# A change to a kernel

A Trainium2 kernel in Tile for eight cores. Each change is traced through the code before it is run; then its result is given, and at the end why.

## The inputs

From the reference program:

~~~python
kernel_name = 'mk_conv_attn_hybrid_d2_conv_nchw256_bb8e4e'
~~~

The reference program's inputs, by name, type and shape, before any split over the cores:

~~~text
x: bfloat16 [8, 256, 64, 64]
L0_conv_W_reduce: bfloat16 [64, 256]
L0_conv_W_proj: bfloat16 [256, 64]
L1_attn_W_qkv: bfloat16 [256, 384]
L1_attn_W_out: bfloat16 [128, 256]
L1_attn_b_out: bfloat16 [256]
L1_ffn_gate_w: bfloat16 [256, 8]
L1_ffn_gate_b: bfloat16 [8]
L1_ffn_w1: bfloat16 [8, 256, 1024]
L1_ffn_b1: bfloat16 [8, 1024]
L1_ffn_w2: bfloat16 [8, 1024, 256]
L1_ffn_b2: bfloat16 [8, 256]
~~~

## The kernel

This version passes the check below. Parts that the changes do not touch are left out, as marked.

~~~python
from contextlib import ExitStack
import numpy as np
import ml_dtypes
from concourse import mybir
import concourse.bass as bass
from concourse.bass_types import dram_disjoint_views
from concourse.libnrt import PhysicalAddress, get_dma_mask_from_physical, logical_to_physical_core_id
F32 = mybir.dt.float32
BF = mybir.dt.bfloat16
I32 = mybir.dt.int32
U32 = mybir.dt.uint32
ACT = mybir.ActivationFunctionType
ALU = mybir.AluOpType
AX = mybir.AxisListType.X
ET = mybir.EngineType
bf16 = ml_dtypes.bfloat16
SEGS = [(0, 4), (4, 8), (12, 8), (20, 8), (28, 4)]
NSEG = len(SEGS)
CH = 512
NSLOT = 1024 + CH
CAPT = 5120.0
def input_shard_spec():
    return {"x": (("core_a", "core_b", "hbm"), None, None, None)}
# ... lines 24 to 41 left out
def _npad():
    rot = (np.arange(4096) + 64) % 4096
    y, x = rot // 64, rot % 64
    ny = np.minimum(y + 3, 63) - np.maximum(y - 3, 0) + 1
    nx = np.minimum(x + 3, 63) - np.maximum(x - 3, 0) + 1
    return (49 - ny * nx).astype(np.float32).reshape(32, 128).T.copy()
def kernel(tc, ins, outs):
    nc = tc.nc
    PE, V, S, G = nc.tensor, nc.vector, nc.scalar, nc.gpsimd
# ... lines 51 to 68 left out
    xd = [nc.dram_tensor(f"xd{s}", (128 * n, 256), BF) for s, (_, n) in enumerate(SEGS)]
    yd = [nc.dram_tensor(f"yd{s}", (128 * n, 256), BF) for s, (_, n) in enumerate(SEGS)]
    S.preload_act_table_set("natural_log_exp_and_others")
    with tc.sbuf_pool(name="const", bufs=1) as cp, tc.sbuf_pool(name="small", bufs=2) as sp:
        PS = {}
        def psf(shape, name):
            t = PS["p"].tile([128, 512], F32, name=name, tag="ps")
            return t
        def psb(name):
            t = PS["p"].tile([128, 1024], BF, name=name, tag="ps")
            return t
        cb = cp.tile([128, 384], BF, name="cb")
        cf = cp.tile([128, 256], F32, name="cf")
        nc.sync.dma_start(out=cb[:], in_=cb_d[:, :])
        ident, tri, ones = cb[:, 0:128], cb[:, 128:256], cb[:, 256:384]
        npad, bmask, emc = cf[:, 0:32], cf[:, 32:160], cf[:, 160:168]
        mk = cp.tile([128, 8], F32, name="mk")
        x1t = cp.tile([128, 32, 256], BF, name="x1t")
        w1s = cp.tile([128, 8, 2, 1024], BF, name="w1s")
        w2s = cp.tile([128, 8, 8, 256], BF, name="w2s")
        b1s = cp.tile([128, 64], F32, name="b1s")
        b2s = cp.tile([128, 16], F32, name="b2s")
        bo = cp.tile([128, 256], BF, name="bo")
        bog = cp.tile([128, 8], F32, name="bog")
        sumg = cp.tile([128, 8], F32, name="sumg")
        gb = cp.tile([128, 8], BF, name="gb")
        G1 = cp.tile([128, 32, 8], F32, name="G1")
        LG = cp.tile([128, 32, 8], F32, name="LG")
        oh = cp.tile([128, 32, 8], BF, name="oh")
        prb = cp.tile([128, 32], F32, name="prb")
        posn = cp.tile([128, 32], F32, name="posn")
        scl = cp.tile([128, 32], F32, name="scl")
        rstd1 = cp.tile([128, 32], F32, name="rstd1")
        mv2 = cp.tile([128, 32, 2], F32, name="mv2")
        rstd2 = cp.tile([128, 32], F32, name="rstd2")
        nmr = cp.tile([128, 32], F32, name="nmr")
        eps5 = cp.tile([128, 1], F32, name="eps5")
        V.memset(eps5[:], 1e-5)
        segc = cp.tile([128, NSEG, 8], F32, name="segc")
        slot = cp.tile([128, 32], U32, name="slot")
        ireg = cp.tile([1, NSEG, 20], I32, name="ireg")
        Mb = cp.tile([128, 2, 264], BF, name="Mb")
        flag = cp.tile([1, 8], I32, name="flag")
        nz = cp.tile([128, 2, 256], BF, name="nz")
        nm = cp.tile([128, 256], mybir.dt.uint16, name="nm")
        with tc.sbuf_pool(name="xp", bufs=1) as xp:
            x1c = xp.tile([128, 2, 4096], BF, name="x1c")
            xn2 = None
            with tc.sbuf_pool(name="ab", bufs=1) as ap, tc.sbuf_pool(name="pt", bufs=9) as ptp, \
                    tc.sbuf_pool(name="w", bufs=2) as wp, tc.psum_pool(name="ps", bufs=8) as pp:
                PS["p"] = pp
                xe = ap.tile([128, 2, 4160], BF, name="xe")
                xh = [x[0, h * 128:(h + 1) * 128].rearrange("c h w -> c (h w)") for h in range(2)]
                wr = ap.tile([64, 256], BF, name="wr")
                wpj = ap.tile([128, 2, 64], BF, name="wpj")
                KA = ap.tile([105, 4096], BF, name="KA")
                QA = ap.tile([105, 4096], BF, name="QA")
                wqkv = ap.tile([128, 2, 384], BF, name="wqkv")
                wout = ap.tile([128, 264], BF, name="wout")
                gw = ap.tile([128, 2, 9], BF, name="gw")
                boc = ap.tile([128, 2], BF, name="boc")
                b1r = ap.tile([64, 128], BF, name="b1r")
                b2r = ap.tile([16, 128], BF, name="b2r")
# ... lines 132 to 149 left out
                for h in range(2):
                    nc.sync.dma_start(out=xe[:, h, 4096:4160], in_=xh[h][:, 0:64])
                nc.sync.dma_start(out=mk[:], in_=mk_d[bass.ds(pid, 1), :, :].rearrange("o p e -> (o p) e"))
                wrT = ap.tile([128, 2, 64], BF, name="wrT")
                t = psb("tw")
# ... lines 155 to 157 left out
                Vt = ap.tile([128, 32, 65], BF, name="Vt")
                V.memset(Vt[:, :, 64:65], 1.0)
                em = ap.tile([128, 32], F32, name="em")
                pad = ap.tile([128, 32], F32, name="pad")
                G.memset(em[:], 0.0)
                crs = [ap.tile([128, 4, 128], BF, name=f"cr{i}") for i in range(2)]
                for i in range(2):
                    G.memset(crs[i][:], 0.0)
                PT = {}
                PTe = [ap.tile([128, 512], BF, name=f"pte{i}") for i in range(2)]
                kv = ap.tile([128, 32, 257], BF, name="kv")
                G.memset(kv[:, :, 256:257], 1.0)
                rmx = ap.tile([128, 4, 128], BF, name="rmx")
                FN = {}
                def feat(g):
# ... lines 173 to 181 left out
                    sq = wp.tile([128, 8, 64], F32, name="sq")
                    S.activation(out=sq[:], in_=t[:].rearrange("p (i r) -> p i r", i=8), func=ACT.Square)
                    ss = sp.tile([128, 8], F32, name="ss")
                    V.tensor_reduce(out=ss[:], in_=sq[:], axis=AX, op=ALU.add)
                    sc = sp.tile([128, 8], F32, name="sc")
# ... lines 187 to 189 left out
                    fn = ap.tile([128, 8, 65], BF, name=f"fn{g}")
                    mm = sp.tile([128, 8], F32, name="mm")
# ... lines 192 to 215 left out
                def s_chunk(i):
# ... lines 217 to 221 left out
                    p = PTe[i] if i < 2 else ptp.tile([128, 512], BF, name="pt")
# ... lines 223 to 232 left out
                def st_s(c):
                    for i in range(0 if c == 0 else 4 * c + 2, min(32, 4 * c + 6)):
                        s_chunk(i)
                def st_pv(c):
# ... lines 237 to 245 left out
                    den = sp.tile([128, 4], F32, name="den")
# ... lines 247 to 251 left out
                CT = {}
                XQ = {}
                def st_ct(c):
                    t = psb("crT")
                    for a in range(4):
                        PE.transpose(t[:, a * 128:(a + 1) * 128], crs[c % 2][:, a, :], ident)
                    corrT = wp.tile([128, 512], BF, name="corrT")
                    S.copy(corrT[:], t[:, 0:512])
                    CT[c] = corrT
                def st_x1(c):
# ... lines 262 to 270 left out
                    xq = wp.tile([128, 2, 512], BF, name="xsq")
                    G.tensor_tensor(out=xq[:], in0=x1c[:, :, cs], in1=x1c[:, :, cs], op=ALU.mult)
                    XQ[c] = xq
                def st_tm(c):
# ... lines 275 to 290 left out
                    mean = sp.tile([128, 4], F32, name="mean1")
                    var = sp.tile([128, 4], F32, name="var1")
# ... lines 293 to 318 left out
                wpT = ap.tile([128, 256], BF, name="wpT")
                wqT = ap.tile([128, 256], BF, name="wqT")
                wkv = ap.tile([128, 2, 256], BF, name="wkv")
                woT = ap.tile([128, 2, 128], BF, name="woT")
                bob = ap.tile([128, 2, 128], BF, name="bob")
                def prep1():
                    G.memset(wpT[64:128, :], 0.0)
                    t = psb("tw")
                    for h in range(2):
                        PE.transpose(t[0:64, h * 128:h * 128 + 128], wpj[:, h, :], ident)
                    V.tensor_copy(wpT[0:64, :], t[0:64, 0:256])
                def prep2():
# ... lines 331 to 338 left out
                    qm = sp.tile([128, 1], F32, name="qm")
# ... lines 340 to 391 left out
                for e in range(8):
# ... lines 393 to 395 left out
                    nc.sync.dma_start(out=w2s[:, e], in_=ins["L1_ffn_w2"][e].rearrange("(t p) d -> p t d", p=128))
                V.tensor_tensor(out=rmx[:, 0:2], in0=rmx[:, 0:2], in1=rmx[:, 2:4], op=ALU.max)
                V.tensor_tensor(out=rmx[:, 0], in0=rmx[:, 0], in1=rmx[:, 1], op=ALU.max)
                t = psb("rT")
                PE.transpose(t[:, 0:128], rmx[:, 0], ident)
                mx = sp.tile([128, 1], F32, name="mx")
                V.tensor_reduce(out=mx[:], in_=t[:, 0:128], axis=AX, op=ALU.max)
                dg = ap.tile([128, 128], BF, name="dg")
                V.tensor_scalar(out=dg[:], in0=ident, scalar1=mx[:], scalar2=None, op0=ALU.mult)
                t = psf(None, "mb")
                PE.matmul(t[:, 0:128], ones, dg[:], start=True, stop=True)
                mxb = ap.tile([128, 128], BF, name="mxb")
                V.tensor_copy(mxb[:], t[:, 0:128])
                cx = psf(None, "ctx")
                for c in range(8):
                    js = slice(4 * c, 4 * c + 4)
                    ek = ptp.tile([128, 4, 128], BF, name="pt")
                    V.tensor_tensor(out=ek[:], in0=kv[:, js, 0:128], in1=mxb[:].unsqueeze(1).to_broadcast([128, 4, 128]), op=ALU.subtract)
                    S.activation(out=ek[:], in_=ek[:], func=ACT.Exp)
                    for a in range(4):
                        j = 4 * c + a
                        PE.matmul(cx[:, 0:129], ek[:, a, :], kv[:, j, 128:257], start=(j == 0), stop=(j == 31))
                rec = sp.tile([128, 1], F32, name="rec")
                V.reciprocal(out=rec[:], in_=cx[:, 128:129])
                V.tensor_scalar(out=rec[:], in0=rec[:], scalar1=float(32 ** -0.5), scalar2=None, op0=ALU.mult)
                Bm = ap.tile([128, 128], BF, name="Bm")
                V.scalar_tensor_tensor(out=Bm[:], in0=cx[:, 0:128], scalar=rec[:], in1=bmask, op0=ALU.mult, op1=ALU.mult)
                t = psf(None, "t2")
                PE.matmul(t[:, 0:256], Bm[:], wqT[:], start=True, stop=True)
                T2 = ap.tile([128, 256], BF, name="T2")
                V.tensor_copy(T2[:], t[:, 0:256])
                for h in range(2):
                    t = psf(None, "M")
                    PE.matmul(t[:, 0:264], T2[:, h * 128:(h + 1) * 128], wout[:], start=True, stop=True)
                    V.tensor_copy(Mb[:, h, :], t[:, 0:264])
            pin = tc.keep_in_program_order
            with tc.sbuf_pool(name="ff", bufs=1) as fp, tc.sbuf_pool(name="hp", bufs=2) as hp, \
                    tc.sbuf_pool(name="hmp", bufs=3) as hmp, \
                    tc.psum_pool(name="ps2", bufs=3) as pp2, tc.psum_pool(name="psh", bufs=3) as pph, \
                    tc.psum_pool(name="psy", bufs=2) as ppy:
                PS["p"] = pp2
                xTs = [fp.tile([128, 2, NSLOT], BF, name=f"xT{i}") for i in range(2)]
                yTs = [fp.tile([128, 2, NSLOT], BF, name=f"yT{i}") for i in range(2)]
                ys_ = [fp.tile([128, 2, CH], BF, name=f"ys{i}") for i in range(2)]
                def init_pads():
                    for i in range(2):
                        G.memset(ys_[i][:], 0.0)
                        G.memset(xTs[i][:, :, 512:NSLOT], 0.0)
                def b3(a, n):
                    return a.unsqueeze(1).to_broadcast([128, n, 8])
                def b8(a, n):
                    return a.unsqueeze(2).to_broadcast([128, n, 8])
                SM = {}
                def attn(s):
                    j0, TPS = SEGS[s]
                    n8 = TPS * 8
                    js = slice(j0, j0 + TPS)
                    s1 = sp.tile([128, 8], F32, name="s1")[:, 0:TPS]
                    s2 = sp.tile([128, 8], F32, name="s2")[:, 0:TPS]
                    g2 = psf(None, "g2")
                    for i in range(TPS):
# ... lines 457 to 461 left out
                        for h in range(2):
                            PE.matmul(tt, xa[h], Mb[:, h, 0:256], start=(h == 0), stop=(h == 1), skip_group_check=True)
                        for h in range(2):
                            PE.matmul(g2[:, i * 8:i * 8 + 8], xa[h], Mb[:, h, 256:264], start=(h == 0), stop=(h == 1), skip_group_check=True)
                        V.scalar_tensor_tensor(out=x1t[:, j, :], in0=tt, scalar=rstd1[:, j:j + 1],
                                               in1=x1t[:, j, :], op0=ALU.mult, op1=ALU.add, accum_out=s1[:, i:i + 1])
                        junk = hp.tile([128, 256], BF, name="junk")
                        S.activation(out=junk[:], in_=x1t[:, j, :], func=ACT.Square, accum_out=s2[:, i:i + 1])
                        yield
                    mean, rs = mv2[:, js, 0], rstd2[:, js]
                    V.tensor_scalar(out=mean, in0=s1[:], scalar1=1.0 / 256, scalar2=None, op0=ALU.mult)
                    msq = sp.tile([128, 8], F32, name="msq")[:, 0:TPS]
                    V.tensor_tensor(out=msq[:], in0=mean, in1=mean, op=ALU.mult)
                    yield
                    V.scalar_tensor_tensor(out=msq[:], in0=s2[:], scalar=1.0 / 256, in1=msq[:], op0=ALU.mult, op1=ALU.subtract)
                    V.tensor_scalar(out=msq[:], in0=msq[:], scalar1=0.0, scalar2=None, op0=ALU.max)
                    yield
# ... lines 479 to 481 left out
                    L = LG[:, js, :]
                    tmp = sp.tile([128, 8, 8], F32, name="tmp")[:, 0:TPS, :]
# ... lines 484 to 492 left out
                    mxl = sp.tile([128, 8], F32, name="mxl")[:, 0:TPS]
                    mx8 = sp.tile([128, 8], F32, name="mx8")[:, 0:TPS]
# ... lines 495 to 503 left out
                    os_ = sp.tile([128, 8], BF, name="os")
                    osf = sp.tile([128, 8], F32, name="osf")
# ... lines 506 to 515 left out
                    PE.matmul(t2[:, 0:8], ones, os_[:], start=True, stop=True, skip_group_check=True)
                    PE.matmul(t2[:, 9:16], ones, os_[:, 0:1].to_broadcast([128, 7]), start=True, stop=False, skip_group_check=True)
                    for e in range(1, 7):
                        PE.matmul(t2[:, 9 + e:16], ones, os_[:, e:e + 1].to_broadcast([128, 7 - e]),
                                  start=False, stop=(e == 6), skip_group_check=True)
                    st8 = sp.tile([128, 8], F32, name="st8")
                    V.memset(st8[:, 0:1], 0.0)
                    yield
                    V.tensor_copy(st8[:, 1:8], t2[:, 9:16])
                    V.tensor_copy(segc[:, s, :], t2[:, 0:8])
                    yield
                    rk = sp.tile([128, 8, 8], F32, name="rk")[:, 0:TPS, :]
                    V.tensor_tensor(out=rk[:], in0=t[:, 0:n8].rearrange("p (a b) -> p a b", b=8), in1=o, op=ALU.mult)
                    V.tensor_reduce(out=posn[:, js], in_=rk[:], axis=AX, op=ALU.add)
                    yield
                    V.tensor_tensor(out=rk[:], in0=o, in1=b3(st8[:], TPS), op=ALU.mult)
                    sl = sp.tile([128, 8], F32, name="sl")[:, 0:TPS]
                    V.tensor_reduce(out=sl[:], in_=rk[:], axis=AX, op=ALU.add)
                    yield
                    V.tensor_tensor(out=slot[:, js], in0=sl[:], in1=posn[:, js], op=ALU.add)
                    yield
                    scat = []
                    xn2 = hp.tile([128, 8, 256], BF, name="xn2")
                    for i in range(TPS):
                        j = j0 + i
                        if i % 2:
                            S.activation(out=xn2[:, i, :], in_=x1t[:, j, :], func=ACT.Identity, scale=rstd2[:, j:j + 1], bias=nmr[:, j:j + 1])
                        else:
                            V.tensor_scalar(out=xn2[:, i, :], in0=x1t[:, j, :], scalar1=rstd2[:, j:j + 1], scalar2=nmr[:, j:j + 1], op0=ALU.mult, op1=ALU.add)
                        sc_ = nc.gpsimd.indirect_dma_start(
                            out=xd[s][:, :], out_offset=bass.IndirectOffsetOnAxis(ap=slot[:, j:j + 1], axis=0),
                            in_=xn2[:, i, :], in_offset=None)
                        for p_ in scat:
# ... lines 549 to 551 left out
                    x_ = hp.tile([128, 8, 256], BF, name="xs")
                    ld_ = nc.sync.dma_start(out=x_[:, 0:TPS], in_=xd[s][:, :].rearrange("(i p) d -> p i d", p=128))
                    for p_ in scat:
                        tc.add_manual_dep(ld_.ins, p_.ins.name, mybir.DependencyInfo(
                            mybir.DependencyClass.Sync, mybir.DependencyReason.DATA), reason="all slots written")
                    SM[s] = x_
                    DUMP = TPS * 128
                    cn = segc[0:1, s, :]
                    has = sp.tile([1, 8], F32, name="has")
                    q1 = sp.tile([1, 8], F32, name="q1")
                    V.tensor_scalar(out=has[:], in0=cn, scalar1=0.5, scalar2=None, op0=ALU.is_gt)
                    V.tensor_scalar(out=ireg[:, s, 9:17], in0=cn, scalar1=1.0, scalar2=float(CH), op0=ALU.max, op1=ALU.min)
                    yield
                    V.scalar_tensor_tensor(out=q1[:], in0=st8[0:1, :], scalar=float(-DUMP), in1=has[:], op0=ALU.add, op1=ALU.mult)
                    V.tensor_scalar(out=ireg[:, s, 0:8], in0=q1[:], scalar1=float(DUMP), scalar2=None, op0=ALU.add)
                    yield
                    if TPS > 4:
                        r3 = sp.tile([1, 3], F32, name="r3")
                        V.tensor_scalar(out=q1[:], in0=cn, scalar1=float(-CH), scalar2=0.0, op0=ALU.add, op1=ALU.max)
                        V.tensor_reduce(out=r3[:, 0:1], in_=q1[:], axis=AX, op=ALU.add)
                        V.tensor_scalar(out=has[:], in0=q1[:], scalar1=0.5, scalar2=None, op0=ALU.is_gt)
                        V.scalar_tensor_tensor(out=q1[:], in0=st8[0:1, :], scalar=float(CH - DUMP), in1=has[:], op0=ALU.add, op1=ALU.mult)
                        V.tensor_reduce(out=r3[:, 1:2], in_=q1[:], axis=AX, op=ALU.add)
                        V.scalar_tensor_tensor(out=q1[:], in0=emc[0:1, :], scalar=-8.0, in1=has[:], op0=ALU.add, op1=ALU.mult)
                        V.tensor_reduce(out=r3[:, 2:3], in_=q1[:], axis=AX, op=ALU.add)
                        V.tensor_scalar(out=ireg[:, s, 17:18], in0=r3[:, 0:1], scalar1=1.0, scalar2=None, op0=ALU.max)
                        V.tensor_scalar(out=ireg[:, s, 8:9], in0=r3[:, 1:2], scalar1=float(DUMP), scalar2=None, op0=ALU.add)
                        V.tensor_scalar(out=ireg[:, s, 18:19], in0=r3[:, 2:3], scalar1=-1.0, scalar2=None, op0=ALU.mult)
                    V.tensor_tensor(out=tmp[:], in0=L, in1=b8(mxl[:], TPS), op=ALU.subtract)
                    yield
                    S.activation(out=tmp[:], in_=tmp[:], func=ACT.Exp)
                    V.tensor_reduce(out=prb[:, js], in_=tmp[:], axis=AX, op=ALU.add)
                    yield
                    V.reciprocal(out=prb[:, js], in_=prb[:, js])
                def load(s):
                    x_, xT = SM[s], xTs[s % 2]
                    TPS = SEGS[s][1]
                    for i in range(0, TPS, 4):
                        t = psb("xTp")
                        t4 = t[:].rearrange("p (h i k) -> p h i k", h=2, i=4)
                        for k in range(4):
                            for h in range(2):
                                pin(PE.transpose(t4[:, h, k, :], x_[:, i + k, h * 128:(h + 1) * 128], ident))
                        o = xT[:, :, i * 128:(i + 4) * 128]
                        ii = t[:].rearrange("p (h i) -> p h i", h=2)
                        if (i // 4) % 2:
                            S.copy(o, ii)
                        else:
                            V.tensor_copy(o, ii)
                        yield
                psr = [PE.shape_register(i) for i in range(4)]
                vsr = [V.shape_register(i) for i in range(4)]
                ssr = [S.shape_register(i) for i in range(4)]
                wr_ = {k: e.alloc_register(f"wreg{k}") for k, e in (("p", PE), ("v", V), ("s", S))}
                IT = {}
                LAST = {}
                def item_begin(n, s, e):
                    xT = xTs[s % 2]
                    i = n % 4
                    dump = SEGS[s][1] * 128
                    st = nc.values_load(ireg[0:1, s, e:e + 1], engines=[ET.DVE], min_val=0, max_val=dump)
                    for kk, eng, sr in (("p", PE, psr), ("v", V, vsr), ("s", S, ssr)):
                        eng.reg_load(wr_[kk], ireg[0:1, s, 9 + e:10 + e])
                        eng.move_shape([sr[i]], [[(1, wr_[kk])]])
                    xq = hp.tile([128, 2, CH], BF, name="xq")
                    V.tensor_copy(xq[:], xT[:, :, bass.ds(st, CH)])
                    hm = hmp.tile([128, 8, CH], BF, name="hm")
                    if e < 8:
                        bi1, bi2, we = b1s[:, e * 8:e * 8 + 8], b2s[:, e * 2:e * 2 + 2], slice(e, e + 1)
                    else:
                        ev_ = nc.values_load(ireg[0:1, s, 18:19], engines=[ET.DVE], min_val=0, max_val=7)
                        ep = nc.values_load(ireg[0:1, s, 18:19], engines=[ET.PE], min_val=0, max_val=7)
                        bx = sp.tile([128, 10], F32, name="bx")
                        V.tensor_copy(bx[:, 0:8], b1s[:, bass.ds(ev_ * 8, 8)])
                        V.tensor_copy(bx[:, 8:10], b2s[:, bass.ds(ev_ * 2, 2)])
                        bi1, bi2, we = bx[:, 0:8], bx[:, 8:10], bass.ds(ep, 1)
                    IT[n] = dict(s=s, e=e, st=st, xq=xq, hm=hm, b1=bi1, b2=bi2, we=we, a=psr[i], b=vsr[i], c=ssr[i])
                def item_l1(n, f):
                    d = IT[n]
                    t = pph.tile([128, 512], F32, name="H", tag="ps")
                    for h in range(2):
                        PE.matmul(t[:].shape_from_register(d["a"]),
                                  w1s[:, d["we"], h, f * 128:(f + 1) * 128].rearrange("p o c -> p (o c)"),
                                  d["xq"][:, h, :].shape_from_register(d["a"]), start=(h == 0), stop=(h == 1))
                    bi = d["b1"][:, f:f + 1]
                    if f % 2 or f == 4:
                        S.activation(out=d["hm"][:, f, :].shape_from_register(d["c"]), in_=t[:].shape_from_register(d["c"]), func=ACT.Relu, bias=bi)
                    else:
                        LAST["v"] = V.tensor_scalar(out=d["hm"][:, f, :].shape_from_register(d["b"]), in0=t[:].shape_from_register(d["b"]),
                                                    scalar1=bi, scalar2=0.0, op0=ALU.add, op1=ALU.max)
                        LAST["bb"] = nc.cur_bb
                def item_l2(n, f):
                    d = IT[n]
                    if f == 0:
                        d["Y"] = [ppy.tile([128, 512], F32, name=f"Y{k}", tag="ps") for k in range(2)]
                    for k in range(2):
                        PE.matmul(d["Y"][k][:].shape_from_register(d["a"]),
                                  w2s[:, d["we"], f, k * 128:(k + 1) * 128].rearrange("p o c -> p (o c)"),
                                  d["hm"][:, f, :].shape_from_register(d["a"]), start=(f == 0), stop=(f == 7))
                    if f == 7:
                        yq = ys_[n % 2]
                        t = d["Y"]
                        V.tensor_scalar(out=yq[:, 1, :].shape_from_register(d["b"]), in0=t[1][:].shape_from_register(d["b"]),
                                        scalar1=d["b2"][:, 1:2], scalar2=None, op0=ALU.add)
                        S.activation(out=yq[:, 0, :].shape_from_register(d["c"]), in_=t[0][:].shape_from_register(d["c"]), func=ACT.Identity, bias=d["b2"][:, 0:1])
                        V.tensor_copy(yTs[d["s"] % 2][:, :, bass.ds(d["st"], CH)], yq[:])
                def ydump(s):
                    yT = yTs[s % 2]
                    TPS = SEGS[s][1]
                    ys = hp.tile([128, 8, 256], BF, name="yr")
                    for i in range(0, TPS, 4):
                        t = psb("yTp")
                        t4 = t[:].rearrange("p (k d) -> p k d", k=4)
                        for k in range(4):
                            for h in range(2):
                                PE.transpose(t4[:, k, h * 128:(h + 1) * 128], yT[:, h, (i + k) * 128:(i + k + 1) * 128], ident)
                        if (i // 4) % 2:
                            S.copy(ys[:, i:i + 4, :], t4)
                        else:
                            V.tensor_copy(ys[:, i:i + 4, :], t4)
                        yield
                    nc.sync.dma_start(out=yd[s][:, :].rearrange("(i p) d -> p i d", p=128), in_=ys[:, 0:TPS])
                    t = psf(None, "fl")
                    for i in range(0, TPS, 2):
                        PE.matmul(t[0:1, :], ones[:, 0:1], ys[:, i:i + 2, :].rearrange("p i d -> p (i d)"), start=(i == 0), stop=(i == TPS - 2))
                    yield
                    fl = sp.tile([1, 2], F32, name="fl")
                    V.tensor_reduce(out=fl[:, 0:1], in_=t[0:1, :], axis=AX, op=ALU.add)
                    V.tensor_tensor(out=fl[:, 1:2], in0=fl[:, 0:1], in1=fl[:, 0:1], op=ALU.subtract)
                    V.tensor_scalar(out=flag[:, s:s + 1], in0=fl[:, 1:2], scalar1=0.0, scalar2=None, op0=ALU.is_equal)
                    yield
                YG = {}
                def gather(s, c):
                    yg = hp.tile([128, 4, 256], BF, name="yg", bufs=3)
                    for a in range(4):
                        j = SEGS[s][0] + 4 * c + a
                        nc.gpsimd.indirect_dma_start(
                            out=yg[:, a, :], out_offset=None, in_=yd[s][:, :],
                            in_offset=bass.IndirectOffsetOnAxis(ap=slot[:, j:j + 1], axis=0))
                    YG[s, c] = yg
                    yield
                def combine(s, c):
                    yg = YG[s, c]
                    q = SEGS[s][0] // 4 + c
                    lds, (ok,) = nc.values_load_multi_w_load_instructions(flag[0:1, s:s + 1], engines=[ET.DVE], min_val=0, max_val=1)
                    if LAST.get("bb") is nc.cur_bb:
                        for i in lds:
                            tc.add_manual_dep(i.ins, LAST["v"].ins.name, mybir.DependencyInfo(
                                mybir.DependencyClass.NoSync, mybir.DependencyReason.DATA), reason="behind this step")
                    with tc.If(ok == 0):
                        for a in range(4):
                            y, sa = yg[:, a, :], scl[:, 4 * q + a:4 * q + a + 1]
# ... lines 704 to 712 left out
                    oc = hp.tile([128, 1024], BF, name="oc")
# ... lines 714 to 725 left out
                def out_cols(q, o, i):
                    if q < 7:
                        return [(o[..., 64 + 512 * q:576 + 512 * q], i)]
                    return [(o[..., 3648:4096], i[..., 0:448]), (o[..., 0:64], i[..., 448:512])]
                def recv(q, total):
                    cc.wait_inc(sems[q], total, acquire=[xi[q][:, :, :]])
                    for h in range(2):
                        o = out[1:8, h * 128:(h + 1) * 128].rearrange("r c h w -> r c (h w)")
                        for oo, ii in out_cols(q, o, xi[q][:, :, h * 512:(h + 1) * 512]):
                            nc.sync.dma_start(out=oo, in_=ii)
# ... lines 736 to 753 left out
                def cap_send():
                    tot = sp.tile([128, 8], F32, name="tot")
                    V.tensor_copy(tot[:], segc[:, 0, :])
                    for s in range(1, NSEG):
                        V.tensor_tensor(out=tot[:], in0=tot[:], in1=segc[:, s, :], op=ALU.add)
                    inc = cc.remote_dma_broadcast_einops(ev[:], tot[:], remote_sem=sems[8], repeat="R p f -> S p R f")
                    cc.wait_inc(sems[8], inc, acquire=[ev[:]])
                    yield
                def cap_apply():
                    t = psf(None, "cnt")
                    PE.matmul(t[:, 0:8], ones[64:128, :], oh[64:128, 31, :], start=True, stop=True)
                    r0 = sp.tile([128, 8], F32, name="r0")
                    V.tensor_copy(r0[:], t[:, 0:8])
                    me = sp.tile([128, 8, 8], F32, name="me")
# ... lines 768 to 770 left out
                    kp = sp.tile([128, 32], F32, name="kp")
                    run = sp.tile([128, 8], F32, name="run")
                    V.tensor_tensor(out=run[:], in0=me[:, 0, :], in1=r0[:], op=ALU.add)
                    for s in range(NSEG):
                        j0, TPS = SEGS[s]
                        js = slice(j0, j0 + TPS)
                        tmp = sp.tile([128, 8, 8], F32, name="tmp")[:, 0:TPS, :]
                        V.tensor_tensor(out=tmp[:], in0=oh[:, js, :], in1=b3(run[:], TPS), op=ALU.mult)
                        if s == NSEG - 1:
                            adj = sp.tile([128, 8], F32, name="adj")
                            V.tensor_tensor(out=adj[64:128, :], in0=me[64:128, 0, :], in1=segc[64:128, s, :], op=ALU.subtract)
                            V.tensor_tensor(out=adj[64:128, :], in0=adj[64:128, :], in1=r0[64:128, :], op=ALU.add)
                            V.tensor_tensor(out=tmp[64:128, TPS - 1, :], in0=oh[64:128, 31, :], in1=adj[64:128, :], op=ALU.mult)
                        yield
                        V.tensor_reduce(out=kp[:, js], in_=tmp[:], axis=AX, op=ALU.add)
                        V.tensor_tensor(out=run[:], in0=run[:], in1=segc[:, s, :], op=ALU.add)
                    V.tensor_tensor(out=kp[:], in0=kp[:], in1=posn[:], op=ALU.add)
                    V.tensor_scalar(out=kp[:], in0=kp[:], scalar1=CAPT - 0.5, scalar2=None, op0=ALU.is_lt)
                    V.tensor_tensor(out=scl[:], in0=kp[:], in1=prb[:], op=ALU.mult)
                ev = cp.tile([128, 8, 8], F32, name="evc")
                xi = [nc.dram_tensor(f"xi{q}", (7, 128, 1024), BF) for q in range(8)]
# ... lines 792 to 795 left out
                def run(g):
                    for _ in g:
                        pass
                run(attn(0))
                init_pads()
                run(attn(1))
                run(load(0))
                items = [(s, e) for s in range(NSEG) for e in range(8 + (SEGS[s][1] > 4))]
                first = {}
                for n, (s, e) in enumerate(items):
                    first.setdefault(s, n)
                LAG = 2
                st_of = lambda s, e: (first[s] + e - 1) * 8
                def land(q):
                    ship(None, None, q)
                    yield
                lane_a = [(0, attn(2)), (st_of(1, 1), attn(3)), (0, attn(4)), (0, cap_send())]
                lane_b = [(36, load(1))]
                for s in range(NSEG - 1):
                    lane_b += [(st_of(s + 1, 1) + LAG + 4, ydump(s)), (0, gather(s, 0))]
                    if s == 1:
                        lane_b += [(st_of(2, 3), cap_apply()), (0, combine(0, 0)), (st_of(2, 6), land(0))]
                    if SEGS[s][1] > 4:
                        lane_b.append((0, gather(s, 1)))
                    if s + 2 < NSEG:
                        lane_b.append((st_of(s + 1, 4), load(s + 2)))
                    if s > 0:
                        q = SEGS[s][0] // 4
                        lane_b += [(st_of(s + 1, 5), combine(s, 0)), (st_of(s + 1, 6), combine(s, 1)), (st_of(s + 1, 7), land(q))]
                        if s < 3:
                            lane_b.append((st_of(s + 1, 8), land(q + 1)))
                lanes = [lane_a, lane_b]
                def step(now, force=None):
                    for bg in lanes:
                        while bg:
                            t0, g = bg[0]
                            if t0 > now and force is None:
                                break
                            if force is not None and not any(g_ is force for _, g_ in bg):
                                break
                            try:
                                next(g)
                                if force is None:
                                    break
                            except StopIteration:
                                bg.pop(0)
                                if g is force:
                                    break
                need = {}
                for t0, g in lane_b:
                    if g.__name__ == "load":
                        need[len(need) + 1] = g
                item_begin(0, *items[0])
                for f in range(8):
                    item_l1(0, f)
                total = len(items) * 8
                for k in range(total + LAG):
                    i1 = k + 8
                    if i1 < total:
                        n, f = divmod(i1, 8)
                        if f == 0:
                            s, e = items[n]
                            if e == 0 and any(g is need[s] for _, g in lane_b):
                                step(k, need[s])
                            item_begin(n, s, e)
                        item_l1(n, f)
                    i2 = k - LAG
                    if i2 >= 0:
                        item_l2(*divmod(i2, 8))
                    step(k)
                while any(lanes):
                    step(10 ** 9)
                ship(None, None, 6)
                run(ydump(NSEG - 1))
                run(gather(NSEG - 1, 0))
                run(combine(NSEG - 1, 0))
                ship(None, None, 7)
                stack.close()
~~~

## The check

Each version is built for the chip and then run in the instruction-level simulator with its race detector on. The run must end, and the outputs must be finite and agree with the reference within bounds. A version can fail by a data race, a semaphore race, a deadlock, NaN or inf, wrong values, a read of memory that it has not written, or a refusal by the build. The simulator fills memory that was never written with NaN and refuses most reads of bytes that still belong to an earlier tile. Tile gives a tile its slot at its first write; tiles of one tag take their slots in the order in which the code first writes them, while other ready work may be reordered; a deadlock over slots is found when the kernel is built. The race detector takes semaphore waits and drains, with what follows from them, as order. Queue order serves between TensorE's matmuls and transposes, except in the row-tile case below; on another engine it does not order a compute instruction's write after an earlier compute instruction's read, whatever the distance. It also counts as data races, when nothing orders them, two engines on one PSUM bank and 32-partition quadrant, reads included; two matmuls from different row tiles of one tiling mode into one bank and quadrant; and two Pool instructions in which different Q7 cores both read or both write the same 16 partitions, the cores being counted from each operand's start partition. A wait on an engine's compute instruction covers its earlier compute instructions. Most reads of SBUF or PSUM bytes last written under another tensor's name are refused, padding included.

## Change 1, to the kernel above

~~~diff
--- before.py
+++ after.py
@@ -16,7 +16,7 @@
 bf16 = ml_dtypes.bfloat16
 SEGS = [(0, 4), (4, 8), (12, 8), (20, 8), (28, 4)]
 NSEG = len(SEGS)
-CH = 512
+CH = 256
 NSLOT = 1024 + CH
 CAPT = 5120.0
 def input_shard_spec():
@@ -109,6 +109,8 @@
         ireg = cp.tile([1, NSEG, 20], I32, name="ireg")
         Mb = cp.tile([128, 2, 264], BF, name="Mb")
         flag = cp.tile([1, 8], I32, name="flag")
+        ovr = cp.tile([1, 4], I32, name="ovr")
+        stf = cp.tile([1, NSEG, 8], F32, name="stf")
         nz = cp.tile([128, 2, 256], BF, name="nz")
         nm = cp.tile([128, 256], mybir.dt.uint16, name="nm")
         with tc.sbuf_pool(name="xp", bufs=1) as xp:
@@ -430,7 +432,7 @@
                     V.tensor_copy(Mb[:, h, :], t[:, 0:264])
             pin = tc.keep_in_program_order
             with tc.sbuf_pool(name="ff", bufs=1) as fp, tc.sbuf_pool(name="hp", bufs=2) as hp, \
-                    tc.sbuf_pool(name="hmp", bufs=3) as hmp, \
+                    tc.sbuf_pool(name="hmp", bufs=4) as hmp, \
                     tc.psum_pool(name="ps2", bufs=3) as pp2, tc.psum_pool(name="psh", bufs=3) as pph, \
                     tc.psum_pool(name="psy", bufs=2) as ppy:
                 PS["p"] = pp2
@@ -557,6 +559,7 @@
                     SM[s] = x_
                     DUMP = TPS * 128
                     cn = segc[0:1, s, :]
+                    V.tensor_copy(stf[:, s, :], st8[0:1, :])
                     has = sp.tile([1, 8], F32, name="has")
                     q1 = sp.tile([1, 8], F32, name="q1")
                     V.tensor_scalar(out=has[:], in0=cn, scalar1=0.5, scalar2=None, op0=ALU.is_gt)
@@ -565,18 +568,9 @@
                     V.scalar_tensor_tensor(out=q1[:], in0=st8[0:1, :], scalar=float(-DUMP), in1=has[:], op0=ALU.add, op1=ALU.mult)
                     V.tensor_scalar(out=ireg[:, s, 0:8], in0=q1[:], scalar1=float(DUMP), scalar2=None, op0=ALU.add)
                     yield
-                    if TPS > 4:
-                        r3 = sp.tile([1, 3], F32, name="r3")
-                        V.tensor_scalar(out=q1[:], in0=cn, scalar1=float(-CH), scalar2=0.0, op0=ALU.add, op1=ALU.max)
-                        V.tensor_reduce(out=r3[:, 0:1], in_=q1[:], axis=AX, op=ALU.add)
-                        V.tensor_scalar(out=has[:], in0=q1[:], scalar1=0.5, scalar2=None, op0=ALU.is_gt)
-                        V.scalar_tensor_tensor(out=q1[:], in0=st8[0:1, :], scalar=float(CH - DUMP), in1=has[:], op0=ALU.add, op1=ALU.mult)
-                        V.tensor_reduce(out=r3[:, 1:2], in_=q1[:], axis=AX, op=ALU.add)
-                        V.scalar_tensor_tensor(out=q1[:], in0=emc[0:1, :], scalar=-8.0, in1=has[:], op0=ALU.add, op1=ALU.mult)
-                        V.tensor_reduce(out=r3[:, 2:3], in_=q1[:], axis=AX, op=ALU.add)
-                        V.tensor_scalar(out=ireg[:, s, 17:18], in0=r3[:, 0:1], scalar1=1.0, scalar2=None, op0=ALU.max)
-                        V.tensor_scalar(out=ireg[:, s, 8:9], in0=r3[:, 1:2], scalar1=float(DUMP), scalar2=None, op0=ALU.add)
-                        V.tensor_scalar(out=ireg[:, s, 18:19], in0=r3[:, 2:3], scalar1=-1.0, scalar2=None, op0=ALU.mult)
+                    mxn = sp.tile([1, 1], F32, name="mxn")
+                    V.tensor_reduce(out=mxn[:], in_=cn, axis=AX, op=ALU.max)
+                    V.tensor_scalar(out=ireg[:, s, 8:9], in0=mxn[:], scalar1=CH + 0.5, scalar2=None, op0=ALU.is_gt)
                     V.tensor_tensor(out=tmp[:], in0=L, in1=b8(mxl[:], TPS), op=ALU.subtract)
                     yield
                     S.activation(out=tmp[:], in_=tmp[:], func=ACT.Exp)
@@ -599,9 +593,9 @@
                         else:
                             V.tensor_copy(o, ii)
                         yield
-                psr = [PE.shape_register(i) for i in range(4)]
-                vsr = [V.shape_register(i) for i in range(4)]
-                ssr = [S.shape_register(i) for i in range(4)]
+                psr = [PE.shape_register(i) for i in range(5)]
+                vsr = [V.shape_register(i) for i in range(5)]
+                ssr = [S.shape_register(i) for i in range(5)]
                 wr_ = {k: e.alloc_register(f"wreg{k}") for k, e in (("p", PE), ("v", V), ("s", S))}
                 IT = {}
                 LAST = {}
@@ -616,45 +610,91 @@
                     xq = hp.tile([128, 2, CH], BF, name="xq")
                     V.tensor_copy(xq[:], xT[:, :, bass.ds(st, CH)])
                     hm = hmp.tile([128, 8, CH], BF, name="hm")
-                    if e < 8:
-                        bi1, bi2, we = b1s[:, e * 8:e * 8 + 8], b2s[:, e * 2:e * 2 + 2], slice(e, e + 1)
-                    else:
-                        ev_ = nc.values_load(ireg[0:1, s, 18:19], engines=[ET.DVE], min_val=0, max_val=7)
-                        ep = nc.values_load(ireg[0:1, s, 18:19], engines=[ET.PE], min_val=0, max_val=7)
-                        bx = sp.tile([128, 10], F32, name="bx")
-                        V.tensor_copy(bx[:, 0:8], b1s[:, bass.ds(ev_ * 8, 8)])
-                        V.tensor_copy(bx[:, 8:10], b2s[:, bass.ds(ev_ * 2, 2)])
-                        bi1, bi2, we = bx[:, 0:8], bx[:, 8:10], bass.ds(ep, 1)
+                    bi1, bi2, we = b1s[:, e * 8:e * 8 + 8], b2s[:, e * 2:e * 2 + 2], slice(e, e + 1)
                     IT[n] = dict(s=s, e=e, st=st, xq=xq, hm=hm, b1=bi1, b2=bi2, we=we, a=psr[i], b=vsr[i], c=ssr[i])
                 def item_l1(n, f):
                     d = IT[n]
-                    t = pph.tile([128, 512], F32, name="H", tag="ps")
-                    for h in range(2):
-                        PE.matmul(t[:].shape_from_register(d["a"]),
+                    if f % 2 == 0:
+                        d["H"] = d["Hs"] if "Hs" in d else pph.tile([128, 2, CH], F32, name="H", tag="ps")
+                    t = d["H"][:, f % 2, :]
+                    for h in range(2):
+                        PE.matmul(t.shape_from_register(d["a"]),
                                   w1s[:, d["we"], h, f * 128:(f + 1) * 128].rearrange("p o c -> p (o c)"),
-                                  d["xq"][:, h, :].shape_from_register(d["a"]), start=(h == 0), stop=(h == 1))
+                                  d["xq"][:, h, :].shape_from_register(d["a"]), start=(h == 0), stop=(h == 1), skip_group_check=True)
                     bi = d["b1"][:, f:f + 1]
                     if f % 2 or f == 4:
-                        S.activation(out=d["hm"][:, f, :].shape_from_register(d["c"]), in_=t[:].shape_from_register(d["c"]), func=ACT.Relu, bias=bi)
+                        S.activation(out=d["hm"][:, f, :].shape_from_register(d["c"]), in_=t.shape_from_register(d["c"]), func=ACT.Relu, bias=bi)
                     else:
-                        LAST["v"] = V.tensor_scalar(out=d["hm"][:, f, :].shape_from_register(d["b"]), in0=t[:].shape_from_register(d["b"]),
+                        LAST["v"] = V.tensor_scalar(out=d["hm"][:, f, :].shape_from_register(d["b"]), in0=t.shape_from_register(d["b"]),
                                                     scalar1=bi, scalar2=0.0, op0=ALU.add, op1=ALU.max)
                         LAST["bb"] = nc.cur_bb
                 def item_l2(n, f):
                     d = IT[n]
                     if f == 0:
-                        d["Y"] = [ppy.tile([128, 512], F32, name=f"Y{k}", tag="ps") for k in range(2)]
+                        d["Y"] = d["Ys"] if "Ys" in d else ppy.tile([128, 2, CH], F32, name="Y", tag="ps")
+                    t = d["Y"]
                     for k in range(2):
-                        PE.matmul(d["Y"][k][:].shape_from_register(d["a"]),
+                        PE.matmul(t[:, k, :].shape_from_register(d["a"]),
                                   w2s[:, d["we"], f, k * 128:(k + 1) * 128].rearrange("p o c -> p (o c)"),
-                                  d["hm"][:, f, :].shape_from_register(d["a"]), start=(f == 0), stop=(f == 7))
+                                  d["hm"][:, f, :].shape_from_register(d["a"]), start=(f == 0 and k == 0), stop=(f == 7), skip_group_check=True)
                     if f == 7:
-                        yq = ys_[n % 2]
-                        t = d["Y"]
-                        V.tensor_scalar(out=yq[:, 1, :].shape_from_register(d["b"]), in0=t[1][:].shape_from_register(d["b"]),
+                        yq = ys_[n % 2 if isinstance(n, int) else 0]
+                        V.tensor_scalar(out=yq[:, 1, :].shape_from_register(d["b"]), in0=t[:, 1, :].shape_from_register(d["b"]),
                                         scalar1=d["b2"][:, 1:2], scalar2=None, op0=ALU.add)
-                        S.activation(out=yq[:, 0, :].shape_from_register(d["c"]), in_=t[0][:].shape_from_register(d["c"]), func=ACT.Identity, bias=d["b2"][:, 0:1])
+                        S.activation(out=yq[:, 0, :].shape_from_register(d["c"]), in_=t[:, 0, :].shape_from_register(d["c"]), func=ACT.Identity, bias=d["b2"][:, 0:1])
                         V.tensor_copy(yTs[d["s"] % 2][:, :, bass.ds(d["st"], CH)], yq[:])
+                def overflow(s):
+                    DUMP = SEGS[s][1] * 128
+                    anyo = nc.values_load(ireg[0:1, s, 8:9], engines=[ET.PE, ET.DVE, ET.Activation], min_val=0, max_val=1)
+                    with tc.If(anyo != 0):
+                        cn, st = segc[0:1, s, :], stf[0:1, s, :]
+                        o8 = [sp.tile([1, 8], F32, name=f"o{k}") for k in range(4)]
+                        blk, pre, ind, tm = [o[:] for o in o8]
+                        V.tensor_scalar(out=blk, in0=cn, scalar1=CH + 0.5, scalar2=None, op0=ALU.is_gt)
+                        for m in (2, 3):
+                            V.scalar_tensor_tensor(out=blk, in0=cn, scalar=m * CH + 0.5, in1=blk, op0=ALU.is_gt, op1=ALU.add)
+                        V.memset(pre[:, 0:1], 0.0)
+                        for e in range(1, 8):
+                            V.tensor_tensor(out=pre[:, e:e + 1], in0=pre[:, e - 1:e], in1=blk[:, e - 1:e], op=ALU.add)
+                        V.tensor_tensor(out=blk, in0=blk, in1=pre, op=ALU.add)
+                        rr = sp.tile([1, 4], F32, name="rr")
+                        off = sp.tile([1, 8], F32, name="off")
+                        bx = sp.tile([128, 10], F32, name="bx")
+                        xq = hp.tile([128, 2, CH], BF, name="xq")
+                        hm = hmp.tile([128, 8, CH], BF, name="hm")
+                        Hs = pph.tile([128, 2, CH], F32, name="H", tag="ps")
+                        Ys = ppy.tile([128, 2, CH], F32, name="Y", tag="ps")
+                        for r in range(DUMP // CH - 1):
+                            V.tensor_scalar(out=ind, in0=pre, scalar1=r + 0.5, scalar2=None, op0=ALU.is_lt)
+                            V.scalar_tensor_tensor(out=ind, in0=blk, scalar=r + 0.5, in1=ind, op0=ALU.is_gt, op1=ALU.mult)
+                            V.tensor_scalar(out=off[:], in0=pre, scalar1=float(-CH), scalar2=float(CH * (r + 1)), op0=ALU.mult, op1=ALU.add)
+                            V.tensor_tensor(out=tm, in0=off[:], in1=st, op=ALU.add)
+                            V.scalar_tensor_tensor(out=tm, in0=tm, scalar=float(-DUMP), in1=ind, op0=ALU.add, op1=ALU.mult)
+                            V.tensor_reduce(out=rr[:, 0:1], in_=tm, axis=AX, op=ALU.add)
+                            V.tensor_tensor(out=tm, in0=cn, in1=off[:], op=ALU.subtract)
+                            V.scalar_tensor_tensor(out=tm, in0=tm, scalar=float(CH), in1=ind, op0=ALU.min, op1=ALU.mult)
+                            V.tensor_reduce(out=rr[:, 1:2], in_=tm, axis=AX, op=ALU.add)
+                            V.scalar_tensor_tensor(out=tm, in0=emc[0:1, :], scalar=-8.0, in1=ind, op0=ALU.add, op1=ALU.mult)
+                            V.tensor_reduce(out=rr[:, 2:3], in_=tm, axis=AX, op=ALU.add)
+                            V.tensor_scalar(out=ovr[:, 0:1], in0=rr[:, 0:1], scalar1=float(DUMP), scalar2=None, op0=ALU.add)
+                            V.tensor_scalar(out=ovr[:, 1:2], in0=rr[:, 1:2], scalar1=1.0, scalar2=None, op0=ALU.max)
+                            V.tensor_scalar(out=ovr[:, 2:3], in0=rr[:, 2:3], scalar1=-1.0, scalar2=None, op0=ALU.mult)
+                            b0 = nc.values_load(ovr[0:1, 0:1], engines=[ET.DVE], min_val=0, max_val=DUMP)
+                            ve = nc.values_load(ovr[0:1, 2:3], engines=[ET.DVE], min_val=0, max_val=7)
+                            pe = nc.values_load(ovr[0:1, 2:3], engines=[ET.PE], min_val=0, max_val=7)
+                            for kk, eng, sr in (("p", PE, psr), ("v", V, vsr), ("s", S, ssr)):
+                                eng.reg_load(wr_[kk], ovr[0:1, 1:2])
+                                eng.move_shape([sr[4]], [[(1, wr_[kk])]])
+                            V.tensor_copy(xq[:], xTs[s % 2][:, :, bass.ds(b0, CH)])
+                            V.tensor_copy(bx[:, 0:8], b1s[:, bass.ds(ve * 8, 8)])
+                            V.tensor_copy(bx[:, 8:10], b2s[:, bass.ds(ve * 2, 2)])
+                            n = ("o", s, r)
+                            IT[n] = dict(s=s, e=8, st=b0, xq=xq, hm=hm, b1=bx[:, 0:8], b2=bx[:, 8:10], we=bass.ds(pe, 1),
+                                         a=psr[4], b=vsr[4], c=ssr[4], Hs=Hs, Ys=Ys)
+                            for f in range(8):
+                                item_l1(n, f)
+                            for f in range(8):
+                                item_l2(n, f)
                 def ydump(s):
                     yT = yTs[s % 2]
                     TPS = SEGS[s][1]
@@ -800,7 +840,7 @@
                 init_pads()
                 run(attn(1))
                 run(load(0))
-                items = [(s, e) for s in range(NSEG) for e in range(8 + (SEGS[s][1] > 4))]
+                items = [(s, e) for s in range(NSEG) for e in range(8)]
                 first = {}
                 for n, (s, e) in enumerate(items):
                     first.setdefault(s, n)
@@ -845,6 +885,7 @@
                 for t0, g in lane_b:
                     if g.__name__ == "load":
                         need[len(need) + 1] = g
+                overflow(0)
                 item_begin(0, *items[0])
                 for f in range(8):
                     item_l1(0, f)
@@ -857,6 +898,8 @@
                             s, e = items[n]
                             if e == 0 and any(g is need[s] for _, g in lane_b):
                                 step(k, need[s])
+                            if e == 0:
+                                overflow(s)
                             item_begin(n, s, e)
                         item_l1(n, f)
                     i2 = k - LAG
~~~

### Trace

1. The diff, hunk by hunk.
- `CH` 512→256, so `NSLOT` is 1280. It resizes `xTs`, `yTs`, `ys_`, `xq`, `hm`.
- New `const` tiles `ovr` and `stf`.
- `hmp` gets 4 buffers.
- `attn` copies `st8` to `stf`. The `r3` block becomes `mxn` and a flag in `ireg[:, s, 8:9]`.
- Shape registers go from 4 to 5 per engine.
- `item_begin` loses its `e == 8` arm.
- `item_l1` packs two `f` in one H bank; `item_l2` packs both `k` in one Y bank.
- New `overflow(s)`.
- `items` has 8 per segment; `overflow` is called before item 0 and before each later segment.

2. Sizes and bounds. H and Y tiles are 2·256·4 = 2048 bytes, one bank. Pools remain 3+3+2 = 8 banks. The resized SBUF tiles shrink: `hm` goes from 3·8192 to 4·4096 bytes. The largest start is `DUMP` = 1024, and 1024+256 = 1280 = `NSLOT`. Columns 512:1280 of both `xTs` are zeroed by `init_pads`, and `load(0)` and `load(1)` fill 0:512 of `xTs[0]` and `xTs[1]`, so every `xq` copy reads written bytes.

3. Who reads the removed words? `ireg` columns 17 and 18 were read only by the removed arm of `item_begin`. Column 17 was reached as `9 + e` at e = 8, and `items` now stops at e = 7, which reads column 16. Column 8 now has its writer in `attn` and its reader in `overflow`. No wait goes with the removed block. `stf` is written from `st8[0:1, :]`, whose column 0 is memset and columns 1:8 copied earlier.

4. H accumulation. Does the odd half's `start=True` harm the even half? By the Trainium skill on PSUM, it clears the bits of the whole bank but no data. The even half has had both h = 0 and h = 1 by then, so it only waits to be read. Trouble would need f=1, h=0 to land between the two even matmuls; they are issued f=0 h=0, f=0 h=1, then f=1 on TensorE, and matmuls complete in program order. VectorE reads f=0 and ScalarE f=1 of one bank, while PE writes it. They are one tensor, and Tile serialises two engines on the same bank of a tensor. At f=4 ScalarE reads both halves. The cost is time.

5. Y accumulation. At f=0, k=0 has `start=True`, k=1 has `start=False`. The k=0 matmul clears the bank over all four quadrants (128 output partitions) even with a register count below 256. It sets bits only on its own columns, below 256. So k=1 at columns 256.. finds clear bits and overwrites, then both add for f=1..7. The reads at f=7, VectorE on half 1 and ScalarE on half 0, share bank and quadrants; again a single tile, so serialised. Within `overflow`, `Ys` restarts with `start` each round, which clears the prior round's bits.

6. Slots at `overflow(1)`: item n=8 begins at i1=64, k=56. `item_l2` has reached i2=53, item 6 f=5; this trip's i2=54 comes after the overflow. Live Y: item 6. Item 5's is finished, so `Ys` takes the second slot, and item 7's Y follows once `Ys` is released. Live `hm`: items 6 and 7, then overflow's, then, once that is released, item 8's: at most three at once, within the new `bufs=4`. `xq`: item 7's matmuls are all issued, so two buffers rotate. H: all of item 7's tiles are finished in code order. No use of an older tile comes after a first write that needs its slot. The same holds at k=120, 184 and 248, and `overflow(0)` starts empty.

7. Block arithmetic. With counts 600 and 300 for experts 0 and 1: `blk` = 2, 1; `pre` = 0, 2; `blk` then becomes 2, 3. Round 0: expert 0, `off` = 256, count min(344, 256) = 256. Round 1: `off` = 512, count 88. Round 2: pre=2 is below 2.5 and blk=3 above, so expert 1, `off` = -512+768 = 256, count 44. Rounds are 1024//256−1 = 3, and 1024 tokens cannot need four extra blocks, since four would need at least 4·256+1 tokens. With DUMP=512 one round is enough likewise. An empty round gives start `DUMP`, count 1, expert 0. The expert formula is that of the removed code, with `ind` in place of `has`; the `emc` contents are left out.

8. Do whole-width `yTs` writes destroy results? Overflow goes first, in ascending expert order. Round 1 above writes 512..768, of which 88 are valid; its tail begins at 600, expert 1's start. Item 1 rewrites 600..856. Round 2 put 856..900 in place, after round 1. Main items then run in ascending order: an item of count c<256 spills into 256−c columns past it, and the next nonempty expert starts at that point and rewrites 256. An item with more than 256 tokens has no tail. So the final contents are right, and the last tail stays below 1280.

9. Overlap with other segments. `overflow(s)` writes `yTs[s % 2]` while items of s−1 still write the other parity. `ydump(s-2)` is finished in code order. `xTs[s % 2]` is loaded: `step(k, need[s])` precedes the call if the load is pending. `ys_[0]` is shared with item 6's later write; tracked accesses order it. `ydump(0)` begins at 64+6=70, while item 7's last l2 is k=65.

10. The conditional. `anyo` is loaded on PE, DVE and Activation, and the body holds only V, S and PE instructions, with their register loads. `tc.If` on a loaded value already serves in `combine`. `LAST["bb"]` set in the body names that block, so the identity test in `combine` fails until a later VectorE step of `item_l1` renews it.

11. Registers. `sr[4]` is rewritten per round after the previous round's users on that engine; `wr_` was already rewritten per item. Whether index 4 exists as a shape register, the Trainium skill does not say. `ovr` is rewritten by VectorE after PE and ScalarE loads of the previous round; that is an ordinary write after read on a tile, which Tile tracks.

12. Does a new block boundary split the manual dependencies between scatters and `ld_`? `attn(2)` has steps 0..55 before k=56; `attn(3)` begins at 64 and `attn(4)` follows in the same lane, near k=120. The yields in `attn` are partly left out, so the exact place of `attn(4)` at 120 cannot be counted. No printed line makes a split fatal.

13. Operands. New tiles on partition 0 are fp32 or int32 and pair with partition-0 inputs, so no VectorE quadrant mismatch arises. Reductions write fp32. `bx` slices are fp32 `[128, 1]` scalars. `pre[:, e:e + 1]` reads column e−1, just written; column 0 is memset. Dynamic slices stay inside: 7·8+8 = 64, 7·2+2 = 16.

14. Weighing. No fault follows from the printed lines. The riskiest new access is k=1's first Y matmul without a start; `start=(f == 0 and k == 0)` on the same bank, issued just before, closes it. Residual doubt is the fifth shape register and the `attn(4)` split at k=120. The forecast is that the version passes.

Verdict before the run: it passes the check (chance of passing: 70 in 100).

### Result

The version passed the check.

## Why change 1 passed

A near version deadlocked:

~~~text
concourse.bass_interp.DeadlockException: Deadlock detected!
Tile hm_2687 (needed by I-2607, BassTileConditionalBlock from kernel.py::649) is waiting for a slot of tag 'hm' (without tag= or offset=, a tile's tag is its name) of pool 'hmp' (bufs=3); only 1 of that tag's slots is held (by hm_2546), but this control-flow block can't start until as many are free as its body uses.
If the tiles on a line above must be live at the same time, raise bufs= for their tag or give some of them another tag.
Core 0, ins I-2970, InstTensorLoad from kernel.py::608 deadlocked waiting for instruction I-2897, InstMoveShape from kernel.py::682 to start in instruction I-2970
[cut]
~~~

From that version to this one (the hunks that bear on the fault; 2 others are left out):

~~~diff
--- before.py
+++ after.py
@@ -433,5 +433,5 @@
             pin = tc.keep_in_program_order
             with tc.sbuf_pool(name="ff", bufs=1) as fp, tc.sbuf_pool(name="hp", bufs=2) as hp, \
-                    tc.sbuf_pool(name="hmp", bufs=3) as hmp, \
+                    tc.sbuf_pool(name="hmp", bufs=4) as hmp, \
                     tc.psum_pool(name="ps2", bufs=3) as pp2, tc.psum_pool(name="psh", bufs=3) as pph, \
                     tc.psum_pool(name="psy", bufs=2) as ppy:
@@ -658,9 +658,14 @@
                             V.tensor_tensor(out=pre[:, e:e + 1], in0=pre[:, e - 1:e], in1=blk[:, e - 1:e], op=ALU.add)
                         V.tensor_tensor(out=blk, in0=blk, in1=pre, op=ALU.add)
+                        rr = sp.tile([1, 4], F32, name="rr")
+                        off = sp.tile([1, 8], F32, name="off")
+                        bx = sp.tile([128, 10], F32, name="bx")
+                        xq = hp.tile([128, 2, CH], BF, name="xq")
+                        hm = hmp.tile([128, 8, CH], BF, name="hm")
+                        Hs = pph.tile([128, 2, CH], F32, name="H", tag="ps")
+                        Ys = ppy.tile([128, 2, CH], F32, name="Y", tag="ps")
                         for r in range(DUMP // CH - 1):
-                            rr = sp.tile([1, 4], F32, name="rr")
                             V.tensor_scalar(out=ind, in0=pre, scalar1=r + 0.5, scalar2=None, op0=ALU.is_lt)
                             V.scalar_tensor_tensor(out=ind, in0=blk, scalar=r + 0.5, in1=ind, op0=ALU.is_gt, op1=ALU.mult)
-                            off = sp.tile([1, 8], F32, name="off")
                             V.tensor_scalar(out=off[:], in0=pre, scalar1=float(-CH), scalar2=float(CH * (r + 1)), op0=ALU.mult, op1=ALU.add)
                             V.tensor_tensor(out=tm, in0=off[:], in1=st, op=ALU.add)
@@ -681,13 +686,10 @@
                                 eng.reg_load(wr_[kk], ovr[0:1, 1:2])
                                 eng.move_shape([sr[4]], [[(1, wr_[kk])]])
-                            xq = hp.tile([128, 2, CH], BF, name="xq")
                             V.tensor_copy(xq[:], xTs[s % 2][:, :, bass.ds(b0, CH)])
-                            bx = sp.tile([128, 10], F32, name="bx")
                             V.tensor_copy(bx[:, 0:8], b1s[:, bass.ds(ve * 8, 8)])
                             V.tensor_copy(bx[:, 8:10], b2s[:, bass.ds(ve * 2, 2)])
-                            hm = hmp.tile([128, 8, CH], BF, name="hm")
                             n = ("o", s, r)
                             IT[n] = dict(s=s, e=8, st=b0, xq=xq, hm=hm, b1=bx[:, 0:8], b2=bx[:, 8:10], we=bass.ds(pe, 1),
-                                         a=psr[4], b=vsr[4], c=ssr[4])
+                                         a=psr[4], b=vsr[4], c=ssr[4], Hs=Hs, Ys=Ys)
                             for f in range(8):
                                 item_l1(n, f)
~~~

The riskiest place is the slot demand of the `tc.If` in `overflow`. The deciding rule comes from the message: a control-flow block "can't start until as many are free as its body uses".

In the near version `hm = hmp.tile(...)` stood inside `for r in range(DUMP // CH - 1)`. For an eight-tile segment that is 1024 // 256 − 1 = 3 rounds, so three `hm` tiles against `bufs=3`. The message shows one slot held, by `hm_2546`, hence two free, and the block cannot start. `InstTensorLoad` I-2970 in turn waits for `InstMoveShape` I-2897, which `overflow` issues.

The holder is likely an item of the previous segment: `overflow(1)` is called at k = 56, while item 7's `item_l2` runs at k = 58 to 65. The message does not name the item.

The passing version allocates `hm` once before the loop, and all rounds reuse it, so the body uses one slot; `bufs=4` leaves room beside items 6 and 7. Whether the hoist alone would pass with `bufs=3` was not run. The block's values stay right because each round rewrites `xq`, `bx` and `hm` as tracked tiles.

On a chip. No chip run of this version is shown, and a pass in the simulator leaves that open.

The trace in hindsight. Step 6 decided it: items 6 and 7 with one body tile, then with item 8, make at most three `hm` tiles at once against four buffers. It works in code order and never states that the block needs its whole demand free at entry, the rule the near version broke.

One sentence of step 3 is false, without effect on its outcome: column 17 was not read by the removed arm of `item_begin`, which read only column 18, but by the `eng.reg_load` of `ireg[0:1, s, 9 + e:10 + e]` at e = 8, a line that stays. Step 7's blocks (600 and 300 tokens give three rounds with 256, 88 and 44) recount correctly.

Step 12's "near k=120" for `attn(4)` is a guess, since the left-out yields of `attn` fix it. Step 7 also rested on the left-out contents of `emc`. The pass settles for this build and simulation the doubts on the fifth shape register and on a split at the new block.

To carry over. When tiles are allocated inside a Tile `If`, count every tile of each tag that the whole body allocates, over all unrolled rounds, and, where the count is within the tag's `bufs`, check that this many slots can be free at entry beside tiles still needed after the block.
